# A change to a kernel

A Trainium2 kernel in raw Bass. Each change is traced through the code before it is run; then its result is given, and at the end why.

## The inputs

The reference program's inputs, by name, type and shape:

~~~text
x: float32 [2, 512, 128]
ctx_1024: float32 [2, 77, 128]
L0_attn_w_q: float32 [128, 64]
L0_attn_w_k: float32 [128, 64]
L0_attn_w_v1: float32 [128, 64]
L0_attn_w_v2: float32 [64, 128]
L0_xattn_Wq: float32 [128, 128]
L0_xattn_bq: float32 [128]
L0_xattn_Wk: float32 [128, 128]
L0_xattn_bk: float32 [128]
L0_xattn_Wv: float32 [128, 128]
L0_xattn_bv: float32 [128]
L0_xattn_Wp: float32 [128, 128]
L0_xattn_bp: float32 [128]
L0_ffn_rw1: float32 [128, 128]
L0_ffn_rb1: float32 [128]
L0_ffn_rw2: float32 [128, 8]
L0_ffn_rb2: float32 [8]
L0_ffn_ew1: float32 [8, 128, 256]
L0_ffn_eb1: float32 [8, 256]
L0_ffn_ew2: float32 [8, 256, 128]
L0_ffn_eb2: float32 [8, 128]
~~~

## The kernel

This version passes the check below.

~~~python
import concourse.bass as bass
from concourse import mybir
B, S, D = 2, 512, 128
P = 128
NT = S // P
KD = 64
TC = 77
NH, HD = 16, 8
HG = 4
NG = NH // HG
GR = HG * HD
REPS = 3
QR = REPS * GR
MR = 2 * HG
GK = HG * TC
NC = 3
CR = -(-GK // NC)
CROWS = [min(CR, GK - c * CR) for c in range(NC)]
NE, FH, TOPK = 8, 256, 2
FC = FH // P
NU = NE * FC
EPS = 1e-5
MASKED = -3.0e38
S1_ORDER = """S00 S01 M00 P10 M01 T00 S02 S10 M02 M10 A00 T01 S03 R00 M03 S11 M11 A01 R01 T02 T10 A02 R02 S12
 M12 T03 A10 R10 A03 R03 N00 N01 T11 S13 M13 A11 R11 N02 T12 X01 A12 Q00 R12 T13 Q01 A13 R13 Q02 Q03 L00 N10
 L01 N11 N12 X11"""
GROUP_ORDER = "00 01 02 03 10 11 12 13"
MORE_QUERIES = {1: [(1, 0)], 2: [(1, 1), (1, 2)], 3: [(1, 3)]}
PARTS2 = dict(a=["attend2:0"], b=["attend2:1"], c=["attend2:2", "den_copy"], d=["attend2:3"], e=["attend2:4"],
              f=["attend2:5", "num_copy"], T=["den_T", "den_inverse"], K=["den_back", "y_scale"],
              P=["project", "residual2"], N=["norm3:0", "norm3:1"], M=["norm3:2"],
              Z=["t_T:2", "t_copy:2", "t_lo"], R=["router", "router_tanh", "router_gate"],
              G=["logits", "top2:0", "tanh"], H=["top2:1"], W=["weights_T", "weights_copy", "weights_split"],
              x=["hidden:0", "silu:0"], y=["hidden:1", "silu:1"], z=["hidden:2", "silu:2"])
TAIL_FILL = {5: "a0 b0 c0 d0 e0 f0 T0", 6: "K0 P0 N0", 7: "M0", 8: "a1 Z0 b1 R0 c1 x0 G0 d1 H0 y0 e1 z0 f1 W0"}
NS = 3
C_ID, C_CAUSAL, C_HMASK, C_VMASK, C_IOTA = 0, 128, 256, 260, 272
C_PICK = 280
C_END = 288
X_WQ, X_WK, X_WV, X_WP = 0, 384, 768, 896
X_BQ, X_BV, X_BP, X_END = 1024, 1028, 1156, 1284
F_RW1, F_RW2, F_RB1, F_EB1, F_RB2, F_END = 0, 128, 136, 137, 153, 161
def schedule():
    out = []
    def add(b, *steps):
        for step in steps:
            name, _, i = step.partition(":")
            out.append((name, b, int(i or 0)))
    def tile1(k, b, n, what):
        steps = {"S": ("scores1",), "M": ("rowmax1", "exp1"), "T": ("probs_T", "probs_copy"),
                 "A": ("attend1",), "R": ("rowinv", "residual1", "stats1")}[what]
        add(b, *(f"{s}:{n}" for s in steps))
    units = [(int(u[0]), int(u[1])) for u in GROUP_ORDER.split()]
    def unit(k, name, i=0, per=1):
        if 0 <= k < len(units):
            b, j = units[k]
            out.append((name, b, per * j + i))
    def queries(b, j):
        add(b, f"query:{j}", f"query_hi:{j}", f"query_lo:{j}")
    def slot(k, *more):
        def scores(i):
            unit(k + 1, "scores2", i, NT)
            unit(k + 1, "rowmax2", i, NT)
        def probs(c):
            unit(k - 1, "keyscores2", c, NC)
            unit(k - 1, "exp2", c, NC)
        probs(0)
        scores(0)
        probs(1)
        scores(1)
        unit(k, "maxima_T")
        unit(k, "maxima_row")
        for at in more:
            queries(*at)
        scores(2)
        probs(2)
        scores(3)
        unit(k + 1, "max_split")
    add(0, "norm1:0", "norm1:1", "context_T", "context_copy", "keys", "keys_hi", "values")
    add(1, "norm1:1")
    add(0, "x_T:0", "x_copy:0", "keys_lo", "value_rows")
    add(1, "keys", "keys_hi", "keys_lo")
    add(0, "project1", "g_copy", "val_copy")
    for what in S1_ORDER.split():
        kind, b, n = what[0], int(what[1]), int(what[2])
        if kind == "P":
            add(b, "x_T:0", "x_copy:0", "values", "value_rows", "project1", "g_copy", "val_copy")
        elif kind == "N":
            add(b, f"norm2:{n}")
        elif kind == "X":
            add(b, "x_T:1", "x_copy:1")
        elif kind == "Q":
            queries(b, n)
        elif kind == "L":
            slot(n - 1)
        else:
            tile1(0, b, n, kind)
    for k in range(1, len(units) + 1):
        slot(k, *MORE_QUERIES.get(k, ()))
        for step in TAIL_FILL.get(k, "").split():
            add(int(step[-1]), *PARTS2[step[:-1]])
    def finish2(b):
        yield ["den_T", "den_inverse"]
        yield ["den_back", "y_scale"]
        yield ["project", "residual2"]
        for part in range(3):
            yield [f"norm3:{part}"]
        for part in "Z R x G H y z W".split():
            yield PARTS2[part]
    def experts(b):
        yield ["weight_row:0", "scale:0"]
        for u in range(NU):
            step = []
            if u + 1 < NU:
                if (u + 1) % FC == 0:
                    step.append(f"weight_row:{(u + 1) // FC}")
                step.append(f"scale:{u + 1}")
            if 3 <= u + 2 < NU:
                step += [f"hidden:{u + 2}", f"silu:{u + 2}"]
            step.append(f"expert:{u}")
            yield step
        yield ["y_copy", "finish", "add_rows"]
    first = list(experts(0))
    second = list(finish2(1)) + list(experts(1))
    for n in range(max(len(first), len(second))):
        for b, steps in ((0, first), (1, second)):
            if n < len(steps):
                add(b, *steps[n])
    return out
def uses(steps, kinds):
    count, use = [0] * B, {}
    for step, b, i in steps:
        if step in kinds:
            use[step, b, i] = count[b]
            count[b] += 1
    return use
def decoder_block(nc, x, ctx, consts, self_w, cross_w, bk_row, ffn_w, eb2, ew1, ew2, out):
    f32, f32r, bf16, u32, i32 = (mybir.dt.float32, mybir.dt.float32r, mybir.dt.bfloat16,
                                 mybir.dt.uint32, mybir.dt.int32)
    ALU, ACT, AX = mybir.AluOpType, mybir.ActivationFunctionType, mybir.AxisListType
    def sb(name, shape, dt=f32):
        return nc.alloc_sbuf_tensor(name, shape, dt)
    def sb2(name, shape, dt=f32):
        return [sb(f"{name}{b}", shape, dt) for b in range(B)]
    def sem(name):
        return nc.alloc_semaphore(name)
    def sem2(name):
        return [sem(f"{name}{b}") for b in range(B)]
    def r(ap):
        return ap.bitcast(f32r)
    x_sb = sb2("x_sb", [P, NT, D])
    cst = sb("cst", [P, C_END])
    ident = cst[:, C_ID:C_ID + P]
    ident_b = sb("ident_b", [P, P], bf16)
    causal_b = sb("causal_b", [P, P], bf16)
    selfw = sb("selfw", [KD, 4 * P])
    crossw = sb("crossw", [P, X_END])
    bkrow = sb("bkrow", [1, NG * QR + TC])
    ffnw = sb("ffnw", [P, F_END])
    eb2_sb = sb("eb2_sb", [NE, D])
    ctx_sb = sb("ctx_sb", [TC, B, D])
    w1_sb = sb("w1_sb", [P, NE, FH])
    w2_sb = sb("w2_sb", [P, NE, FC, D])
    w1_hi = sb("w1_hi", [P, NE, FH])
    w1_lo = sb("w1_lo", [P, NE, FH])
    stats = sb("stats", [P, 3, B, NT, 6])
    meanvar = sb("meanvar", [P, 3, B, NT, 2])
    ln_var = sb("ln_var", [P, 3, B, NT])
    ln_half = sb("ln_half", [P, 3, B, NT], i32)
    ln_root = sb("ln_root", [P, 3, 4, B, NT], i32)
    ln_tmp = sb("ln_tmp", [P, 3, 6, B, NT])
    xn = sb2("xn", [P, NT, D])
    a_sb = sb("a_sb", [P, P])
    w12 = sb("w12", [P, P])
    xT = sb2("xT", [P, S])
    gT = sb2("gT", [P, S])
    val = sb2("val", [P, NT, D])
    negmax = sb("negmax", [P, B, NT])
    rowsum = sb("rowsum", [P, B, NT])
    rowinv_sb = sb("rowinv", [P, B, NT])
    prob = [[sb(f"prob{b}_{i}", [P, (i + 1) * P]) for i in range(NT)] for b in range(B)]
    probT = [[sb(f"probT{b}_{i}", [P, (i + 1) * P]) for i in range(NT)] for b in range(B)]
    x1 = sb2("x1", [P, NT, D])
    x1b = sb2("x1b", [P, NT, D])
    ctxT = sb("ctxT", [P, B, HG, TC])
    k_split = sb2("k_split", [QR + MR, NG, TC])
    k_diag = sb2("k_diag", [QR + MR, NG, GK])
    v_rows = sb2("v_rows", [CR, NC, D])
    v_diag = sb2("v_diag", [CR, NC, D])
    ones_diag = sb("ones_diag", [CR, NC, GR])
    q_split = [[sb(f"q_split{b}_{j}", [QR + MR, S]) for j in range(NG)] for b in range(B)]
    max2 = sb("max2", [P, B, NG, NT, HG])
    max2_split = sb("max2_split", [P, B, NG, NT, MR])
    prob2 = [[sb(f"prob2_{b}_{n}", [P, S]) for n in range(NG * NC)] for b in range(B)]
    den_inv = sb("den_inv", [P, B, NT, NH])
    den_sb = [prob[b][NT - 1] for b in range(B)]
    num_sb = [probT[b][NT - 1] for b in range(B)]
    den_inv8, yT = val, gT
    x2 = x1b
    res = x_sb
    tT_hi = sb2("tT_hi", [P, S])
    tT_lo = sb2("tT_lo", [P, S])
    logits = sb("logits", [P, B, NT, NE])
    top8 = sb("top8", [P, B, NT, 8])
    top8_at = sb("top8_at", [P, B, NT, 8], u32)
    top_at = sb("top_at", [P, B, NT, TOPK])
    gap = sb("gap", [P, B, NT])
    gap_tanh = sb("gap_tanh", [P, B, NT])
    w_top = sb("w_top", [P, B, TOPK, NT])
    w_hot = sb("w_hot", [P, B, TOPK, NT, NE])
    w_part = sb("w_part", [P, B, TOPK, NT, NE])
    w_all = sb("w_all", [P, B, NT, NE])
    wT_split = sb2("wT_split", [32 + NE, S])
    pick = sb("pick", [32 + NE, NE])
    tT = [prob2[b][0] for b in range(B)]
    routT = [prob2[b][1] for b in range(B)]
    y_sb = [prob2[b][2] for b in range(B)]
    hid = [prob2[b][3:3 + NS] for b in range(B)]
    hidw = [prob2[b][3 + NS:3 + 2 * NS] for b in range(B)]
    wT = [prob2[b][3 + 2 * NS] for b in range(B)]
    out_sb = x1
    router_z, router_th = y_sb, [prob2[b][4 + 2 * NS] for b in range(B)]
    bank = [[nc.alloc_psum_tensor(f"bank{b}_{n}", [P, 512], f32) for n in range(4)] for b in range(B)]
    T, U, V, W = ([bank[b][n] for b in range(B)] for n in range(4))
    d_const, d_self, d_ctx, d_cross, d_bk, d_ffn, d_eb2, d_ew1, d_ew2, d_out = (
        sem(n) for n in ("d_const", "d_self", "d_ctx", "d_cross", "d_bk", "d_ffn", "d_eb2", "d_ew1",
                         "d_ew2", "d_out"))
    d_x = sem2("d_x")
    dve_step, pool_step, mask_ready, aw_mm, aw_ready, ctxT_mm, ctxT_ready, ones_ready, pick_ready, w1_ready = (
        sem(n) for n in ("dve_step", "pool_step", "mask_ready", "aw_mm", "aw_ready", "ctxT_mm",
                         "ctxT_ready", "ones_ready", "pick_ready", "w1_ready"))
    norm_ready, norm_T_mm, norm_T_ready = (sem2(n) for n in ("norm_ready", "norm_T_mm", "norm_T_ready"))
    g_mm, g_ready, v_mm, v_ready = (sem2(n) for n in ("g_mm", "g_ready", "v_mm", "v_ready"))
    k_mm, k_hi, k_lo, k_ready = (sem2(n) for n in ("k_mm", "k_hi", "k_lo", "k_ready"))
    v2_mm, v2_rows, v2_ready = (sem2(n) for n in ("v2_mm", "v2_rows", "v2_ready"))
    s_mm, s_max, p_ready = (sem2(n) for n in ("s_mm", "s_max", "p_ready"))
    pT_mm, pT_ready, o_mm, x1_ready, x1b_ready = (
        sem2(n) for n in ("pT_mm", "pT_ready", "o_mm", "x1_ready", "x1b_ready"))
    inv_ready, stat_ready, aggr_ready = (sem2(n) for n in ("inv_ready", "stat_ready", "aggr_ready"))
    q_mm, q_hi, vw_read = (sem2(n) for n in ("q_mm", "q_hi", "vw_read"))
    s2_mm, m_split, tu_mm, tu_read = (sem2(n) for n in ("s2_mm", "m_split", "tu_mm", "tu_read"))
    den_mm, num_mm, den_ready, num_ready, dT_mm, dinv_ready, rT_mm, yT_ready, wp_mm, x2_ready = (
        sem2(n) for n in ("den_mm", "num_mm", "den_ready", "num_ready", "dT_mm", "dinv_ready", "rT_mm", "yT_ready",
                          "wp_mm", "x2_ready"))
    res_ready, tT_hi_ready, tT_lo_ready, rout_tanh, rout_z, hid_mm, rout_ready, lg_mm, lg_ready, gap_ready, tanh_ready = (
        sem2(n) for n in ("res_ready", "tT_hi_ready", "tT_lo_ready", "rout_tanh", "rout_z", "hid_mm", "rout_ready", "lg_mm",
                          "lg_ready", "gap_ready", "tanh_ready"))
    w_ready, wT_mm, wT_full, wT_hi, wT_lo = (
        sem2(n) for n in ("w_ready", "wT_mm", "wT_full", "wT_hi", "wT_lo"))
    wb_mm, z_mm, silu_ready, hidw_ready, e_mm, y_ready, yo_mm, out_ready = (
        sem2(n) for n in ("wb_mm", "z_mm", "silu_ready", "hidw_ready", "e_mm", "y_ready", "yo_mm",
                          "out_ready"))
    SCHEDULE = schedule()
    vw_use = uses(SCHEDULE, ("query", "scores2"))
    tu_use = {at: n + 1 for at, n in uses(SCHEDULE, ("maxima_T", "keyscores2")).items()}
    x_rows = x.rearrange("b (t p) d -> p b t d", p=P)
    out_rows = out.rearrange("b (t p) d -> p b t d", p=P)
    with nc.Block() as block:
        @block.sync
        def _(sp):
            sp.dma_start(x_sb[0][:, :, :], x_rows[:, 0]).then_inc(d_x[0], 16)
            sp.dma_start(cst[:, :], consts).then_inc(d_const, 16)
            sp.dma_start(x_sb[1][:, :, :], x_rows[:, 1]).then_inc(d_x[1], 16)
            sp.dma_start(bkrow[:, :], bk_row).then_inc(d_bk, 16)
            sp.dma_start(w1_sb[:, :, :], ew1.rearrange("e d h -> d e h")).then_inc(d_ew1, 16)
            sp.dma_start(ffnw[:, :], ffn_w).then_inc(d_ffn, 16)
            sp.dma_start(eb2_sb[:, :], eb2).then_inc(d_eb2, 16)
            for b in range(B):
                sp.wait_ge(out_ready[b], 1)
                sp.dma_start(out_rows[:, b], out_sb[b][:, :, :]).then_inc(d_out, 16)
            sp.wait_ge(d_out, 16 * B)
        @block.gpsimd
        def _(pool):
            g = nc.gpsimd
            steps = [0]
            def link(ins):
                steps[0] += 1
                ins.then_inc(pool_step, 1)
                pool.wait_ge(pool_step, steps[0])
            for b in range(B):
                link(g.memset(k_split[b][QR:QR + MR, :, :], 1.0))
            for b in range(B):
                link(g.memset(wT_split[b][:, :], 0.0))
            pool.wait_ge(d_const, 16)
            g.tensor_copy(ident_b[:, :], ident).then_inc(mask_ready, 1)
            g.tensor_copy(causal_b[:, :], cst[:, C_CAUSAL:C_CAUSAL + P]).then_inc(mask_ready, 1)
            vmask = cst[0:CR, C_VMASK:C_VMASK + NC * HG]
            g.tensor_copy(ones_diag[:, :, :].rearrange("p c (h d) -> p (c h) d", d=HD),
                          vmask.unsqueeze(2).broadcast_to([CR, NC * HG, HD])).then_inc(ones_ready, 1)
            hmask = cst[0:QR + MR, C_HMASK:C_HMASK + HG]
            for b in range(B):
                pool.wait_ge(k_lo[b], 1)
                for j in range(NG):
                    g.tensor_tensor(
                        r(k_diag[b][:, j, :]).rearrange("p (h t) -> p h t", h=HG),
                        k_split[b][:, j, :].unsqueeze(1).broadcast_to([QR + MR, HG, TC]),
                        hmask.unsqueeze(2).broadcast_to([QR + MR, HG, TC]), ALU.mult).then_inc(k_ready[b], 1)
            for b in range(B):
                for c in range(NC):
                    k = CROWS[c]
                    pool.wait_ge(v2_rows[b], c + 1)
                    g.tensor_tensor(
                        v_diag[b][0:k, c, :].rearrange("p (j h d) -> p j h d", j=NG, h=HG),
                        v_rows[b][0:k, c, :].rearrange("p (j h d) -> p j h d", j=NG, h=HG),
                        vmask[0:k, c * HG:(c + 1) * HG].unsqueeze(1).unsqueeze(3)
                        .broadcast_to([k, NG, HG, HD]), ALU.mult).then_inc(v2_ready[b], 1)
            g.tensor_copy(r(pick[:, :]), cst[0:32 + NE, C_PICK:C_PICK + NE]).then_inc(pick_ready, 1)
            pool.wait_ge(d_ew1, 16)
            for e in range(NE):
                link(g.tensor_copy(r(w1_hi[:, e, :]), w1_sb[:, e, :]))
                g.tensor_tensor(r(w1_lo[:, e, :]), w1_sb[:, e, :], w1_hi[:, e, :],
                                ALU.subtract).then_inc(w1_ready, 1)
                if e % 4 == 3:
                    b = e // 4
                    pool.wait_ge(x1_ready[b], NT)
                    g.tensor_tensor(x1b[b][:, :, :], x1[b][:, :, :],
                                    crossw[:, X_BP:X_BP + D].unsqueeze(1).broadcast_to([P, NT, D]),
                                    ALU.add).then_inc(x1b_ready[b], 1)
            for b in range(B):
                pool.wait_ge(norm_ready[b], 3 * NT)
                g.tensor_tensor(res[b][:, :, :], x2[b][:, :, :], xn[b][:, :, :], ALU.add).then_inc(res_ready[b], 1)
        @block.scalar
        def _(act):
            a = nc.scalar
            act.dma_start(selfw[:, :], self_w).then_inc(d_self, 16)
            act.dma_start(ctx_sb[:, :, :], ctx.rearrange("b t d -> t b d")).then_inc(d_ctx, 16)
            act.dma_start(crossw[:, :], cross_w).then_inc(d_cross, 16)
            act.dma_start(w2_sb[:, :, :, :], ew2.rearrange("e (c h) d -> h e c d", h=P)).then_inc(d_ew2, 16)
            act.wait_ge(aw_mm, 1)
            a.activation(a_sb[:, :], T[1][:, 0:P], ACT.Copy, scale=float(KD) ** -0.5).then_inc(aw_ready, 1)
            a.activation(w12[:, :], T[1][:, P:2 * P], ACT.Copy).then_inc(aw_ready, 1)
            def x_copy(b, stage):
                act.wait_ge(norm_T_mm[b], stage + 1)
                a.activation(xT[b][:, :], T[b][:, :], ACT.Copy).then_inc(norm_T_ready[b], 1)
            def context_copy(b, _):
                act.wait_ge(ctxT_mm, 1)
                for n in range(B):
                    a.activation(ctxT[:, n, :, :], W[0][:, n * TC:(n + 1) * TC].unsqueeze(1)
                                 .broadcast_to([P, HG, TC]), ACT.Copy).then_inc(ctxT_ready, 1)
            def g_copy(b, _):
                act.wait_ge(g_mm[b], 1)
                a.activation(gT[b][:, :], T[b][:, :], ACT.Copy).then_inc(g_ready[b], 1)
            def keys_hi(b, _):
                act.wait_ge(k_mm[b], 1)
                a.activation(r(k_split[b][0:QR, :, :]),
                             W[b][0:QR, 0:GK].rearrange("p (j t) -> p j t", j=NG), ACT.Copy).then_inc(k_hi[b], 1)
            def exp1(b, n):
                i = NT - 1 - n
                act.wait_ge(s_max[b], n + 1)
                a.activation(prob[b][i][:, :], (V, U)[n % 2][b][:, 0:(i + 1) * P], ACT.Exp,
                             bias=negmax[:, b, i:i + 1], accum_out=rowsum[:, b, i:i + 1]).then_inc(p_ready[b], 1)
            def probs_copy(b, n):
                i = NT - 1 - n
                act.wait_ge(pT_mm[b], n + 1)
                a.activation(probT[b][i][:, :], W[b][:, 0:(i + 1) * P], ACT.Copy).then_inc(pT_ready[b], 1)
            def query_hi(b, j):
                act.wait_ge(q_mm[b], j + 1)
                a.activation(r(q_split[b][j][0:QR, :]), (V, W)[vw_use["query", b, j] % 2][b][0:QR, :],
                             ACT.Identity, bias=crossw[0:QR, X_BQ + j:X_BQ + j + 1]).then_inc(q_hi[b], 1)
            def maxima_row(b, j):
                n = tu_use["maxima_T", b, j]
                act.wait_ge(tu_mm[b], n)
                a.activation(r(q_split[b][j][QR:QR + MR, :]), (T, U)[n % 2][b][0:MR, :],
                             ACT.Copy).then_inc(tu_read[b], 1)
            def exp2(b, at):
                n, c = tu_use["keyscores2", b, at], at % NC
                act.wait_ge(tu_mm[b], n)
                a.activation(prob2[b][at][0:CROWS[c], :], (T, U)[n % 2][b][0:CROWS[c], :],
                             ACT.Exp, scale=float(HD) ** -0.5).then_inc(tu_read[b], 1)
            def den_copy(b, _):
                act.wait_ge(den_mm[b], 1)
                a.activation(den_sb[b][:, :], W[b][:, :], ACT.Copy).then_inc(den_ready[b], 1)
            def num_copy(b, _):
                act.wait_ge(num_mm[b], 1)
                a.activation(num_sb[b][:, :], V[b][:, :], ACT.Copy).then_inc(num_ready[b], 1)
            def t_copy(b, stage):
                act.wait_ge(norm_T_mm[b], stage + 1)
                a.activation(tT[b][:, :], T[b][:, :], ACT.Copy).then_inc(norm_T_ready[b], 1)
                a.activation(r(tT_hi[b][:, :]), T[b][:, :], ACT.Copy).then_inc(tT_hi_ready[b], 1)
            def router_tanh(b, _):
                act.wait_ge(d_ffn, 16)
                act.wait_ge(hid_mm[b], 1)
                a.activation(router_z[b][:, :], U[b][:, :], ACT.Identity,
                             bias=ffnw[:, F_RB1:F_RB1 + 1]).then_inc(rout_z[b], 1)
                act.wait_ge(rout_z[b], 1)
                a.activation(router_th[b][:, :], router_z[b][:, :], ACT.Tanh,
                             scale=0.5).then_inc(rout_tanh[b], 1)
            def tanh(b, _):
                act.wait_ge(gap_ready[b], 1)
                a.activation(gap_tanh[:, b, :], gap[:, b, :], ACT.Tanh, scale=0.5).then_inc(tanh_ready[b], 1)
            def weights_copy(b, _):
                act.wait_ge(wT_mm[b], 1)
                a.activation(wT[b][0:NE, :], V[b][0:NE, :], ACT.Copy).then_inc(wT_full[b], 1)
            def silu(b, u):
                act.wait_ge(z_mm[b], u + 1)
                if u >= NS:
                    act.wait_ge(hidw_ready[b], u - NS + 1)
                a.activation(hid[b][u % NS][:, :], (T, U)[u % 2][b][:, :], ACT.Silu,
                             bias=ffnw[:, F_EB1 + u:F_EB1 + u + 1]).then_inc(silu_ready[b], 1)
            def y_copy(b, _):
                act.wait_ge(e_mm[b], NU)
                a.activation(y_sb[b][:, :], W[b][:, :], ACT.Copy).then_inc(y_ready[b], 1)
            parts = dict(x_copy=x_copy, context_copy=context_copy, g_copy=g_copy, keys_hi=keys_hi, exp1=exp1,
                         probs_copy=probs_copy, query_hi=query_hi, maxima_row=maxima_row, exp2=exp2,
                         den_copy=den_copy, num_copy=num_copy, t_copy=t_copy, router_tanh=router_tanh,
                         tanh=tanh, weights_copy=weights_copy, silu=silu, y_copy=y_copy)
            for step, b, i in SCHEDULE:
                if step in parts:
                    parts[step](b, i)
        @block.vector
        def _(dve):
            v = nc.vector
            steps = [0]
            def mark(ins):
                steps[0] += 1
                ins.then_inc(dve_step, 1)
            def link(ins):
                mark(ins)
                dve.wait_ge(dve_step, steps[0])
            def row_stats(stage, b, t, src):
                v.bn_stats(stats[:, stage, b, t, :], src[:, t, :]).then_inc(stat_ready[b], 1)
            def reciprocal_root(stage, b, part):
                var, half, root = ln_var[:, stage, b], ln_half[:, stage, b], ln_root[:, stage, :, b]
                if part == 0:
                    link(v.tensor_scalar(var, meanvar[:, stage, b, :, 1], EPS, None, ALU.add))
                    link(v.tensor_scalar(half, var.bitcast(i32), 1, None, ALU.arith_shift_right))
                    link(v.tensor_scalar(root[:, 0], half, -1.0, float(0x5f3759df), ALU.mult, ALU.add))
                for k in ((0,), (1, 2))[part]:
                    y0, y1 = root[:, k].bitcast(f32), root[:, k + 1].bitcast(f32)
                    h0, h1 = ln_tmp[:, stage, 2 * k, b], ln_tmp[:, stage, 2 * k + 1, b]
                    link(v.scalar_tensor_tensor(h0, y0, -0.5, y0, ALU.mult, ALU.mult))
                    link(v.tensor_tensor(h1, h0, var, ALU.mult))
                    link(v.scalar_tensor_tensor(y1, h1, 1.5, y0, ALU.add, ALU.mult))
            def row_aggregates(stage, b):
                dve.wait_ge(stat_ready[b], NT * (stage + 1))
                for t in range(NT):
                    v.bn_aggr(meanvar[:, stage, b, t, :], stats[:, stage, b, t, :]).then_inc(aggr_ready[b], 1)
                dve.wait_ge(aggr_ready[b], NT * (stage + 1))
            def normalise(stage, b, src):
                if stage > 0:
                    dve.wait_ge(norm_T_mm[b], stage)
                for t in range(NT):
                    v.tensor_scalar(xn[b][:, t, :], src[:, t, :], meanvar[:, stage, b, t, 0:1],
                                    ln_root[:, stage, 3, b, t:t + 1].bitcast(f32), ALU.subtract,
                                    ALU.mult).then_inc(norm_ready[b], 1)
            def norm1(b, part):
                if part == 0:
                    for n in range(B):
                        dve.wait_ge(d_x[n], 16)
                        for t in range(NT):
                            row_stats(0, n, t, x_sb[n])
                    for n in range(B):
                        row_aggregates(0, n)
                    for k in range(2):
                        reciprocal_root(0, slice(0, B), k)
                else:
                    normalise(0, b, x_sb[b])
            def norm2(b, part):
                if part == 0:
                    row_aggregates(1, b)
                if part < 2:
                    reciprocal_root(1, b, part)
                else:
                    normalise(1, b, x1[b])
            def norm3(b, part):
                if part == 0:
                    dve.wait_ge(x2_ready[b], 1)
                    for t in range(NT):
                        row_stats(2, b, t, x2[b])
                    row_aggregates(2, b)
                if part < 2:
                    reciprocal_root(2, b, part)
                else:
                    normalise(2, b, x2[b])
            def val_copy(b, _):
                dve.wait_ge(v_mm[b], 1)
                v.tensor_copy(val[b][:, :, :], U[b][:, :].rearrange("p (t d) -> p t d", d=D)
                              ).then_inc(v_ready[b], 1)
            def keys_lo(b, _):
                dve.wait_ge(k_hi[b], 1)
                v.tensor_tensor(r(k_split[b][2 * GR:QR, :, :]),
                                W[b][2 * GR:QR, 0:GK].rearrange("p (j t) -> p j t", j=NG),
                                k_split[b][2 * GR:QR, :, :], ALU.subtract).then_inc(k_lo[b], 1)
            def value_rows(b, _):
                dve.wait_ge(d_cross, 16)
                dve.wait_ge(v2_mm[b], 1)
                for c in range(NC):
                    k = CROWS[c]
                    v.tensor_tensor(v_rows[b][0:k, c, :], V[b][0:k, c * D:(c + 1) * D],
                                    crossw[0:k, X_BV:X_BV + D], ALU.add).then_inc(v2_rows[b], 1)
            def rowmax1(b, n):
                i = NT - 1 - n
                dve.wait_ge(s_mm[b], n + 1)
                v.tensor_reduce(negmax[:, b, i:i + 1], (V, U)[n % 2][b][:, 0:(i + 1) * P], AX.X, ALU.max,
                                negate=True).then_inc(s_max[b], 1)
            def rowinv(b, n):
                i = NT - 1 - n
                dve.wait_ge(p_ready[b], n + 1)
                v.reciprocal(rowinv_sb[:, b, i:i + 1], rowsum[:, b, i:i + 1]).then_inc(inv_ready[b], 1)
            def residual1(b, n):
                i = NT - 1 - n
                dve.wait_ge(inv_ready[b], n + 1)
                dve.wait_ge(o_mm[b], n + 1)
                v.scalar_tensor_tensor(x1[b][:, i, :], T[b][:, i * P:(i + 1) * P],
                                       rowinv_sb[:, b, i:i + 1], x_sb[b][:, i, :], ALU.mult,
                                       ALU.add).then_inc(x1_ready[b], 1)
            def stats1(b, n):
                dve.wait_ge(x1_ready[b], n + 1)
                row_stats(1, b, NT - 1 - n, x1[b])
            def query_lo(b, j):
                dve.wait_ge(q_hi[b], j + 1)
                v.scalar_tensor_tensor(r(q_split[b][j][GR:2 * GR, :]),
                                       (V, W)[vw_use["query", b, j] % 2][b][GR:2 * GR, :],
                                       crossw[GR:2 * GR, X_BQ + j:X_BQ + j + 1],
                                       q_split[b][j][GR:2 * GR, :], ALU.add, ALU.subtract
                                       ).then_inc(vw_read[b], 1)
            def rowmax2(b, at):
                n, j, i = vw_use["scores2", b, at], at // NT, at % NT
                dve.wait_ge(s2_mm[b], at + 1)
                v.tensor_reduce(max2[:, b, j, i, :],
                                (V, W)[n % 2][b][:, 0:GK].rearrange("p (h t) -> p h t", h=HG), AX.X,
                                ALU.max, negate=True).then_inc(vw_read[b], 1)
            def max_split(b, j):
                dve.wait_ge(vw_read[b], vw_use["scores2", b, NT * j + NT - 1] + 1)
                hi, lo = max2_split[:, b, j, :, 0:HG], max2_split[:, b, j, :, HG:MR]
                link(v.tensor_copy(r(hi), max2[:, b, j, :, :]))
                v.tensor_tensor(r(lo), max2[:, b, j, :, :], hi, ALU.subtract).then_inc(m_split[b], 1)
            def den_inverse(b, _):
                dve.wait_ge(dT_mm[b], 1)
                link(v.reciprocal(den_inv[:, b, :, :],
                                  W[b][:, :].rearrange("p (t h d) -> p t h d", t=NT, d=HD)[:, :, :, 0]))
                v.tensor_copy(den_inv8[b][:, :, :].rearrange("p t (h d) -> p t h d", d=HD),
                              den_inv[:, b, :, :].unsqueeze(3).broadcast_to([P, NT, NH, HD])
                              ).then_inc(dinv_ready[b], 1)
            def y_scale(b, _):
                dve.wait_ge(rT_mm[b], 1)
                dve.wait_ge(num_ready[b], 1)
                v.tensor_tensor(yT[b][:, :], num_sb[b][:, :], W[b][:, :], ALU.mult).then_inc(yT_ready[b], 1)
            def residual2(b, _):
                dve.wait_ge(wp_mm[b], 1)
                dve.wait_ge(x1b_ready[b], 1)
                v.tensor_tensor(x2[b][:, :, :], x1b[b][:, :, :],
                                V[b][:, :].rearrange("p (t d) -> p t d", d=D), ALU.add).then_inc(x2_ready[b], 1)
            def t_lo(b, _):
                dve.wait_ge(tT_hi_ready[b], 1)
                v.tensor_tensor(r(tT_lo[b][:, :]), T[b][:, :], tT_hi[b][:, :],
                                ALU.subtract).then_inc(tT_lo_ready[b], 1)
            def router_gate(b, _):
                dve.wait_ge(rout_tanh[b], 1)
                dve.wait_ge(rout_z[b], 1)
                v.scalar_tensor_tensor(routT[b][:, :], router_th[b][:, :], 1.0, router_z[b][:, :], ALU.add,
                                       ALU.mult).then_inc(rout_ready[b], 1)
            def top2(b, part):
                lg = logits[:, b]
                if part == 0:
                    dve.wait_ge(d_ffn, 16)
                    dve.wait_ge(lg_mm[b], 1)
                    link(v.scalar_tensor_tensor(
                        lg, V[b][:, 0:NT * NE].rearrange("p (t e) -> p t e", e=NE), 0.5,
                        ffnw[:, F_RB2:F_RB2 + NE].unsqueeze(1).broadcast_to([P, NT, NE]), ALU.mult, ALU.add))
                    for t in range(NT):
                        mark(v.max(top8[:, b, t, :], lg[:, t, :]))
                    dve.wait_ge(dve_step, steps[0])
                    v.tensor_tensor(gap[:, b, :], top8[:, b, :, 1], top8[:, b, :, 0],
                                    ALU.subtract).then_inc(gap_ready[b], 1)
                    for t in range(NT):
                        mark(v.max_index(top8_at[:, b, t, :], top8[:, b, t, :], lg[:, t, :]))
                    dve.wait_ge(dve_step, steps[0])
                    mark(v.tensor_copy(top_at[:, b, :, :], top8_at[:, b, :, 0:TOPK]))
                    return
                dve.wait_ge(dve_step, steps[0])
                for k in range(TOPK):
                    mark(v.tensor_tensor(w_hot[:, b, k], cst[:, C_IOTA:C_IOTA + NE].unsqueeze(1)
                                         .broadcast_to([P, NT, NE]),
                                         top_at[:, b, :, k].unsqueeze(2).broadcast_to([P, NT, NE]),
                                         ALU.is_equal))
                dve.wait_ge(tanh_ready[b], 1)
                for k in range(TOPK):
                    mark(v.tensor_scalar(w_top[:, b, k, :], gap_tanh[:, b, :], (-0.5, 0.5)[k], 0.5,
                                         ALU.mult, ALU.add))
                dve.wait_ge(dve_step, steps[0])
                for k in range(TOPK):
                    mark(v.tensor_tensor(w_part[:, b, k], w_hot[:, b, k],
                                         w_top[:, b, k, :].unsqueeze(2).broadcast_to([P, NT, NE]), ALU.mult))
                dve.wait_ge(dve_step, steps[0])
                v.tensor_tensor(w_all[:, b], w_part[:, b, 0], w_part[:, b, 1], ALU.add).then_inc(w_ready[b], 1)
            def weights_split(b, _):
                dve.wait_ge(wT_full[b], 1)
                v.tensor_copy(r(wT_split[b][0:NE, :]), V[b][0:NE, :]).then_inc(wT_hi[b], 1)
                dve.wait_ge(wT_hi[b], 1)
                v.tensor_tensor(r(wT_split[b][32:32 + NE, :]), V[b][0:NE, :], wT_split[b][0:NE, :],
                                ALU.subtract).then_inc(wT_lo[b], 1)
            def scale(b, u):
                dve.wait_ge(silu_ready[b], u + 1)
                dve.wait_ge(wb_mm[b], u // FC + 1)
                if u >= NS:
                    dve.wait_ge(e_mm[b], u - NS + 1)
                v.tensor_tensor(hidw[b][u % NS][:, :], hid[b][u % NS][:, :], V[b][:, :],
                                ALU.mult).then_inc(hidw_ready[b], 1)
            def add_rows(b, _):
                dve.wait_ge(yo_mm[b], 1)
                dve.wait_ge(res_ready[b], 1)
                v.tensor_tensor(out_sb[b][:, :, :], res[b][:, :, :],
                                T[b][:, :].rearrange("p (t d) -> p t d", d=D), ALU.add).then_inc(out_ready[b], 1)
            parts = dict(norm1=norm1, norm2=norm2, norm3=norm3, val_copy=val_copy, keys_lo=keys_lo,
                         value_rows=value_rows, rowmax1=rowmax1, rowinv=rowinv, residual1=residual1,
                         stats1=stats1, query_lo=query_lo, rowmax2=rowmax2, max_split=max_split,
                         den_inverse=den_inverse, y_scale=y_scale, residual2=residual2, t_lo=t_lo, router_gate=router_gate,
                         top2=top2, weights_split=weights_split, scale=scale, add_rows=add_rows)
            for step, b, i in SCHEDULE:
                if step in parts:
                    parts[step](b, i)
        @block.tensor
        def _(pe):
            mm, tr = nc.tensor.matmul, nc.tensor.transpose
            def cols(i):
                return slice(i * P, (i + 1) * P)
            pe.wait_ge(d_self, 16)
            mm(T[1][:, 0:P], selfw[:, 0:P], selfw[:, P:2 * P], start=True, stop=True)
            mm(T[1][:, P:2 * P], selfw[:, 2 * P:3 * P], selfw[:, 3 * P:4 * P], start=True,
               stop=True).then_inc(aw_mm, 1)
            pe.wait_ge(d_const, 16)
            def x_T(b, stage):
                if stage == 0 and b == 1:
                    pe.wait_ge(aw_ready, 2)
                if stage == 1:
                    pe.wait_ge(x1_ready[b], NT)
                for t in range(NT):
                    pe.wait_ge(norm_ready[b], NT * stage + t + 1)
                    last = tr(T[b][:, cols(t)], xn[b][:, t, :], ident)
                last.then_inc(norm_T_mm[b], 1)
            def context_T(b, _):
                pe.wait_ge(d_ctx, 16)
                for n in range(B):
                    last = tr(W[0][:, n * TC:(n + 1) * TC], ctx_sb[:, n, :], ident[0:TC, 0:TC])
                last.then_inc(ctxT_mm, 1)
            def project1(b, _):
                pe.wait_ge(aw_ready, 2)
                pe.wait_ge(norm_T_ready[b], 1)
                mm(T[b][:, :], a_sb[:, :], xT[b][:, :], start=True, stop=True).then_inc(g_mm[b], 1)
                for t in range(NT):
                    last = mm(U[b][:, cols(t)], xT[b][:, cols(t)], w12[:, :], start=True, stop=True)
                last.then_inc(v_mm[b], 1)
            def keys(b, _):
                pe.wait_ge(d_cross, 16)
                pe.wait_ge(d_bk, 16)
                pe.wait_ge(ctxT_ready, B)
                for j in range(NG):
                    k_out = W[b][0:QR, j * TC:(j + 1) * TC]
                    mm(k_out, crossw[:, X_WK + j * QR:X_WK + (j + 1) * QR], ctxT[:, b, 0, :], start=True,
                       stop=False)
                    last = mm(k_out, bkrow[0:1, j * QR:(j + 1) * QR], bkrow[0:1, NG * QR:NG * QR + TC],
                              start=False, stop=True)
                last.then_inc(k_mm[b], 1)
            def values(b, _):
                flat = ctxT[:, b, :, :].rearrange("p h t -> p (h t)")
                for c in range(NC):
                    last = mm(V[b][0:CROWS[c], cols(c)], flat[:, c * CR:c * CR + CROWS[c]],
                              crossw[:, X_WV:X_WV + D], start=True, stop=True)
                last.then_inc(v2_mm[b], 1)
            def scores1(b, n):
                i = NT - 1 - n
                if n == 0:
                    pe.wait_ge(mask_ready, 2)
                    pe.wait_ge(g_ready[b], 1)
                    pe.wait_ge(v2_rows[b], NC)
                elif n == 1:
                    pe.wait_ge(v_ready[b], 1)
                else:
                    pe.wait_ge(p_ready[b], n - 1)
                sc = (V, U)[n % 2][b]
                mm(sc[:, 0:(i + 1) * P], gT[b][:, cols(i)], xT[b][:, 0:(i + 1) * P], start=True, stop=False)
                mm(sc[:, cols(i)], ident_b[:, :], causal_b[:, :], start=False, stop=True).then_inc(s_mm[b], 1)
            def probs_T(b, n):
                i = NT - 1 - n
                pe.wait_ge(p_ready[b], n + 1)
                if n > 0:
                    pe.wait_ge(pT_ready[b], n)
                else:
                    pe.wait_ge(k_lo[b], 1)
                for k in range(i + 1):
                    last = tr(W[b][:, cols(k)], prob[b][i][:, cols(k)], ident)
                last.then_inc(pT_mm[b], 1)
            def attend1(b, n):
                i = NT - 1 - n
                if n == 0:
                    pe.wait_ge(g_ready[b], 1)
                else:
                    pe.wait_ge(x1_ready[b], n)
                pe.wait_ge(pT_ready[b], n + 1)
                for k in range(i + 1):
                    last = mm(T[b][:, cols(i)], probT[b][i][:, cols(k)], val[b][:, k, :],
                              start=(k == 0), stop=(k == i))
                last.then_inc(o_mm[b], 1)
            def query(b, j):
                n = vw_use["query", b, j]
                if n >= 2:
                    pe.wait_ge(vw_read[b], n - 1)
                elif n == 0:
                    pe.wait_ge(p_ready[b], NT)
                    pe.wait_ge(norm_T_ready[b], 2)
                else:
                    pe.wait_ge(pT_ready[b], NT)
                mm((V, W)[n % 2][b][0:QR, :], crossw[:, X_WQ + j * QR:X_WQ + (j + 1) * QR], xT[b][:, :],
                   start=True, stop=True).then_inc(q_mm[b], 1)
            def scores2(b, at):
                n, j, i = vw_use["scores2", b, at], at // NT, at % NT
                pe.wait_ge(vw_read[b], vw_use["query", b, j] + 1)
                pe.wait_ge(vw_read[b], n - 1)
                pe.wait_ge(k_ready[b], j + 1)
                mm((V, W)[n % 2][b][:, 0:GK], r(q_split[b][j][0:QR, cols(i)]), r(k_diag[b][0:QR, j, :]),
                   start=True, stop=True).then_inc(s2_mm[b], 1)
            def maxima_T(b, j):
                n = tu_use["maxima_T", b, j]
                pe.wait_ge(m_split[b], j + 1)
                if n >= 3:
                    pe.wait_ge(tu_read[b], n - 2)
                for i in range(NT):
                    last = tr((T, U)[n % 2][b][0:MR, cols(i)], max2_split[:, b, j, i, :], ident)
                last.then_inc(tu_mm[b], 1)
            def keyscores2(b, at):
                n, j, c = tu_use["keyscores2", b, at], at // NC, at % NC
                if n >= 3:
                    pe.wait_ge(tu_read[b], n - 2)
                pe.wait_ge(tu_read[b], tu_use["maxima_T", b, j])
                mm((T, U)[n % 2][b][0:CROWS[c], :], r(k_diag[b][:, j, c * CR:c * CR + CROWS[c]]),
                   r(q_split[b][j][:, :]), start=True, stop=True).then_inc(tu_mm[b], 1)
            def attend2(b, part):
                c, dst = part % NC, (W, V)[part // NC]
                if part == 0:
                    pe.wait_ge(ones_ready, 1)
                    pe.wait_ge(vw_read[b], NG + NG * NT)
                    pe.wait_ge(tu_read[b], NG + NG * NC)
                if part == NC:
                    pe.wait_ge(v2_ready[b], NC)
                k = CROWS[c]
                for j in range(NG):
                    lhsT = v_diag[b][0:k, c, j * GR:(j + 1) * GR] if dst is V else ones_diag[0:k, c, :]
                    last = mm(dst[b][j * GR:(j + 1) * GR, :], lhsT, prob2[b][j * NC + c][0:k, :],
                              start=(c == 0), stop=(c == NC - 1), tile_position=(0, j * GR))
                if c == NC - 1:
                    last.then_inc((den_mm, num_mm)[part // NC][b], 1)
            def den_T(b, _):
                pe.wait_ge(den_ready[b], 1)
                for i in range(NT):
                    last = tr(W[b][:, cols(i)], den_sb[b][:, cols(i)], ident)
                last.then_inc(dT_mm[b], 1)
            def den_back(b, _):
                pe.wait_ge(dinv_ready[b], 1)
                for i in range(NT):
                    last = tr(W[b][:, cols(i)], den_inv8[b][:, i, :], ident)
                last.then_inc(rT_mm[b], 1)
            def project(b, _):
                pe.wait_ge(yT_ready[b], 1)
                for i in range(NT):
                    last = mm(V[b][:, cols(i)], yT[b][:, cols(i)], crossw[:, X_WP:X_WP + D], start=True,
                              stop=True)
                last.then_inc(wp_mm[b], 1)
            def router(b, _):
                pe.wait_ge(d_ffn, 16)
                pe.wait_ge(norm_T_ready[b], 3)
                mm(U[b][:, :], ffnw[:, F_RW1:F_RW1 + P], tT[b][:, :], start=True, stop=True).then_inc(hid_mm[b], 1)
            def logits_(b, _):
                pe.wait_ge(rout_ready[b], 1)
                pe.wait_ge(x2_ready[b], 1)
                for t in range(NT):
                    last = mm(V[b][:, t * NE:(t + 1) * NE], routT[b][:, cols(t)], ffnw[:, F_RW2:F_RW2 + NE],
                              start=True, stop=True)
                last.then_inc(lg_mm[b], 1)
            def weights_T(b, _):
                pe.wait_ge(w_ready[b], 1)
                for t in range(NT):
                    last = tr(V[b][0:NE, cols(t)], w_all[:, b, t, :], ident)
                last.then_inc(wT_mm[b], 1)
            def hidden(b, u):
                e, c = u // FC, u % FC
                h = slice(c * P, (c + 1) * P)
                if u == 0:
                    pe.wait_ge(tT_lo_ready[b], 1)
                elif u == 1:
                    pe.wait_ge(rout_z[b], 1)
                else:
                    pe.wait_ge(silu_ready[b], u - 1)
                pe.wait_ge(w1_ready, e + 1)
                z = (T, U)[u % 2][b][:, :]
                mm(z, r(w1_hi[:, e, h]), r(tT_hi[b][:, :]), start=True, stop=False)
                mm(z, r(w1_lo[:, e, h]), r(tT_hi[b][:, :]), start=False, stop=False)
                mm(z, r(w1_hi[:, e, h]), r(tT_lo[b][:, :]), start=False, stop=True).then_inc(z_mm[b], 1)
            def weight_row(b, e):
                if e == 0:
                    pe.wait_ge(pick_ready, 1)
                    pe.wait_ge(wT_lo[b], 1)
                    pe.wait_ge(d_eb2, 16)
                    mm(W[b][:, :], eb2_sb[:, :], wT[b][0:NE, :], start=True, stop=False)
                else:
                    pe.wait_ge(hidw_ready[b], FC * e)
                mm(V[b][:, :], r(pick[:, e:e + 1]).broadcast_to([32 + NE, P]), r(wT_split[b][:, :]), start=True,
                   stop=True).then_inc(wb_mm[b], 1)
            def expert(b, u):
                e, c = u // FC, u % FC
                pe.wait_ge(d_ew2, 16)
                pe.wait_ge(hidw_ready[b], u + 1)
                mm(W[b][:, :], w2_sb[:, e, c, :], hidw[b][u % NS][:, :], start=False,
                   stop=(u == NU - 1)).then_inc(e_mm[b], 1)
            def finish(b, _):
                pe.wait_ge(y_ready[b], 1)
                for i in range(NT):
                    last = tr(T[b][:, cols(i)], y_sb[b][:, cols(i)], ident)
                last.then_inc(yo_mm[b], 1)
            parts = dict(x_T=x_T, t_T=x_T, context_T=context_T, project1=project1, keys=keys,
                         values=values, scores1=scores1, probs_T=probs_T, attend1=attend1, query=query,
                         scores2=scores2, maxima_T=maxima_T, keyscores2=keyscores2, attend2=attend2,
                         den_T=den_T, den_back=den_back, project=project, router=router, logits=logits_,
                         weights_T=weights_T, hidden=hidden, weight_row=weight_row, expert=expert,
                         finish=finish)
            for step, b, i in SCHEDULE:
                if step in parts:
                    parts[step](b, i)
def kernel(**inputs):
    import numpy as np
    import concourse.bacc as bacc
    from concourse.bass_utils import run_bass_kernel_spmd
    a = {k: np.ascontiguousarray(v) for k, v in inputs.items()}
    row = np.arange(P)
    causal = np.where(row[None, :] > row[:, None], MASKED, 0.0)
    hrow = np.where(row < QR, (row % GR) // HD, (row - QR) % HG)
    hmask = hrow[:, None] == np.arange(HG)[None, :]
    pair = np.arange(NC)[None, :] * CR + row[:, None]
    vmask = ((pair // TC)[:, :, None] == np.arange(HG)[None, None, :]).reshape(P, NC * HG)
    iota = np.tile(np.arange(NE)[None, :], (P, 1))
    pick = (row % 32)[:, None] == np.arange(NE)[None, :]
    consts = np.concatenate([np.eye(P), causal, hmask, vmask, iota, pick], 1).astype(np.float32)
    def rep(w):
        parts = [w[..., j * GR:(j + 1) * GR] for j in range(NG) for _ in range(REPS)]
        return np.concatenate(parts, -1)
    def across(v):
        return np.tile(v[None, :], (P, 1))
    self_w = np.concatenate([a["L0_attn_w_q"].T, a["L0_attn_w_k"].T, a["L0_attn_w_v1"].T,
                             a["L0_attn_w_v2"]], 1)
    bq = np.concatenate([rep(a["L0_xattn_bq"]).reshape(NG, QR).T, np.zeros((P - QR, NG), np.float32)], 0)
    cross_w = np.concatenate([rep(a["L0_xattn_Wq"].T), rep(a["L0_xattn_Wk"].T), a["L0_xattn_Wv"].T,
                              a["L0_xattn_Wp"].T, bq, across(a["L0_xattn_bv"]), across(a["L0_xattn_bp"])], 1)
    bk_row = np.concatenate([rep(a["L0_xattn_bk"]), np.ones(TC, np.float32)])[None, :]
    ffn_w = np.concatenate([a["L0_ffn_rw1"], a["L0_ffn_rw2"], a["L0_ffn_rb1"][:, None],
                            a["L0_ffn_eb1"].reshape(NU, P).T, across(a["L0_ffn_rb2"])], 1)
    arrays = {"x": a["x"], "ctx": a["ctx_1024"], "consts": consts, "self_w": self_w, "cross_w": cross_w,
              "bk_row": bk_row, "ffn_w": ffn_w, "eb2": a["L0_ffn_eb2"], "ew1": a["L0_ffn_ew1"],
              "ew2": a["L0_ffn_ew2"]}
    arrays = {k: np.ascontiguousarray(v) for k, v in arrays.items()}
    nc = bacc.Bacc("TRN2", target_bir_lowering=False, num_devices=1)
    aps = [nc.dram_tensor(f"in_{k}", v.shape, mybir.dt.float32, kind="ExternalInput").ap()
           for k, v in arrays.items()]
    out = nc.dram_tensor("out", (B, S, D), mybir.dt.float32, kind="ExternalOutput").ap()
    decoder_block(nc, *aps, out)
    result = run_bass_kernel_spmd(nc, [{f"in_{k}": v for k, v in arrays.items()}], core_ids=[0])
    return result.results[0]["out"]
~~~

## The check

Each version is built for the chip and then run in the instruction-level simulator with its race detector on. The run must end, and the outputs must be finite and agree with the reference within bounds. A version can fail by a data race, a semaphore race, a deadlock, NaN or inf, wrong values, a read of memory that it has not written, or a refusal by the build. The simulator fills memory that was never written with NaN and refuses most reads of bytes that still belong to an earlier tile.

## Change 1, to the kernel above

~~~diff
--- before.py
+++ after.py
@@ -25,7 +25,7 @@
  M12 T03 A10 R10 A03 R03 N00 N01 T11 S13 M13 A11 R11 N02 T12 X01 A12 Q00 R12 T13 Q01 A13 R13 Q02 Q03 L00 N10
  L01 N11 N12 X11"""
 GROUP_ORDER = "00 01 02 03 10 11 12 13"
-MORE_QUERIES = {1: [(1, 0)], 2: [(1, 1), (1, 2)], 3: [(1, 3)]}
+MORE_QUERIES = {1: [(1, 0), (1, 1)], 2: [(1, 2), (1, 3)]}
 PARTS2 = dict(a=["attend2:0"], b=["attend2:1"], c=["attend2:2", "den_copy"], d=["attend2:3"], e=["attend2:4"],
               f=["attend2:5", "num_copy"], T=["den_T", "den_inverse"], K=["den_back", "y_scale"],
               P=["project", "residual2"], N=["norm3:0", "norm3:1"], M=["norm3:2"],
@@ -70,12 +70,14 @@
         scores(1)
         unit(k, "maxima_T")
         unit(k, "maxima_row")
-        for at in more:
-            queries(*at)
+        for b, j in more:
+            add(b, f"query:{j}")
         scores(2)
         probs(2)
         scores(3)
         unit(k + 1, "max_split")
+        for b, j in more:
+            add(b, f"query_hi:{j}", f"query_lo:{j}")
     add(0, "norm1:0", "norm1:1", "context_T", "context_copy", "keys", "keys_hi", "values")
     add(1, "norm1:1")
     add(0, "x_T:0", "x_copy:0", "keys_lo", "value_rows")
~~~

### Trace

1. The diff, in order.
 - `MORE_QUERIES`: the batch 1 queries move from slots 1, 2, 2, 3 to slots 1, 1, 2, 2. This touches V[1], W[1], `vw_use` and `vw_read[1]`.
 - In `slot`, `queries(*at)` becomes only `add(b, f"query:{j}")` at the old place, before `scores(2)`.
 - After `max_split`, a new loop adds `query_hi` and `query_lo`. This touches `q_hi[1]`, `q_split[1][j]`, and the order on ScalarE and VectorE. No shape, buffer or instruction is new.

2. Names. Does the loop's `b, j` disturb a closure? `scores` and `probs` take `i` and `c`; `unit` binds its own `b, j`; `add` takes `b` as an argument. Slots -1 and 0 pass no `more`. `queries` stays in use for Q00 to Q03, so batch 0 still gets adjacent triples. Closed.

3. Use numbers. Slot k issues `scores2` for unit k+1: slot 1 gives (0,2), slot 2 gives (0,3), slot 3 gives (1,0). For batch 1 the PE order is therefore query 0, 1, 2, 3 as n = 0..3, then `scores2` at = 0..15 as n = 4..19. Banks by `(V, W)[n % 2]`: queries take V, W, V, W; at 0 takes V; at 15 takes W.

4. `vw_read[1]` says only how many reads are done, so must VectorE's order equal that numbering? Its batch 1 order is `query_lo` 0, 1 (end of slot 1), 2, 3 (end of slot 2), then `rowmax2` 0..15 from slot 3. Of the reads that `vw_read` counts, the delayed lows cross only batch 0 `rowmax2`, which count on `vw_read[0]`. The orders agree: read n brings the count to n+1. Had a query stayed in slot 3 the delay would have crossed batch 1 `rowmax2`; the new table has no entry 3.

5. Bank reuse on PE.
 - Query 0 (V): `p_ready[b], NT` covers all `exp1` reads of V and U, and `norm_T_ready[b], 2` covers xT.
 - Query 1 (W): `pT_ready[b], NT` covers all `probs_copy` reads of W; `keys_lo`'s reads were covered by `k_lo` in `probs_T`.
 - Query 2 (V): `vw_read >= 1`, the low of query 0. Query 3 (W): `vw_read >= 2`, the low of query 1.
 - at 0, n = 4 (V): `vw_read >= 3`, the low of query 2. at 15, n = 19 (W): `vw_read >= 18`, the read of n = 17.
 Every overwrite waits on the previous reader of its bank.

6. Could the ScalarE read of a bank outlast the wait on `vw_read`? `query_lo` begins with `dve.wait_ge(q_hi[b], j + 1)`, and `q_hi` fires on completion of `query_hi`, so each low read follows the high read. This also keeps ScalarE and VectorE off one bank together: `query_hi:1` may read W while `query_lo:0` reads V, which the Trainium skill's PSUM page allows, since collisions are per bank and quadrant.

7. With two queries issued before the first high, does `q_mm` still name the right one? `query_hi` j waits `q_mm >= j+1`. PE matmuls complete in program order, as the TensorE page states, so a count already at 2 still implies query 0 landed. A larger count meets the wait harmlessly.

8. Cycles. Slot 2's query 2 needs slot 1's `query_lo:0`. On VectorE that stands behind `max_split` of (0,2), which needs the slot 1 `scores(3)`; PE issues that before slot 2. On ScalarE `query_hi:0` stands behind `exp2` of `probs(2)`, also fed by slot 1 PE work. Slot 3's first `scores2` of (1,0) needs three lows, all queued by the end of slot 2. Slot 1's query 0 needs X11's copy, queued before slot 1. Every wait points backwards in the schedule, so no cycle forms.

9. `q_split[1][j]` consumers. `scores2` waits `vw_read >= vw_use[query]+1`, and at 0 its `n - 1` = 3; j = 1 starts at n = 8 with 7, so both halves of rows 0:96 are written. `maxima_row` fills rows 96:104, and `keyscores2` waits `tu_read` at `tu_use["maxima_T", ...]`, with the query rows already ordered by the earlier `scores2` on PE.

10. Totals and first T/U uses. `attend2` waits `vw_read >= NG + NG * NT` = 20, and 4 + 16 reads arrive. `maxima_T` (1,0) is n = 1 (U), and the next use is T; both are freed by query 0's waits, which still precede on PE. `max_split` for (1,0) waits `vw_use` of at 3, n = 7, so 8; four lows and four maxima give exactly 8.

11. Weighing. No fault was met. The riskiest access is query 2's overwrite of V[1] with its low now deferred; `pe.wait_ge(vw_read[b], n - 1)` closes it, because batch 1's read order still matches its use order. The forecast is a pass, with only the timing altered.

Verdict before the run: it passes the check (chance of passing: 96 in 100).

### Result

The version passed the check.

## Why change 1 passed

A near version failed with a data race:

~~~text
PsumBankConflict: PSUM bank conflict (core 0): PE WRITE(bank1_3) and the earlier Activation READ(bank1_3) both use PSUM bank 7, partitions 0-31, and nothing orders them: the earlier instruction is Activation instruction #53 and engine PE is only synchronized with Activation instructions through #50.
Prior Instruction I-235 : ACT Activation wait:S[q_mm1]>=4 out=[dt.float32r@q_split1_3_set:[[512, 96], [1, 512]]] in=[dt.float32@bank1_3_set:[[512, 96], [1, 512]], dt.float32@crossw_set+1027:[[1284, 96], [1, 1]], 1, 0] func=ActivationFunctionType.Identity  update:S[q_hi1]++1
[cut]
~~~

From that version to this one:

~~~diff
--- before.py
+++ after.py
@@ -26,5 +26,5 @@
  L01 N11 N12 X11"""
 GROUP_ORDER = "00 01 02 03 10 11 12 13"
-MORE_QUERIES = {1: [(1, 0), (1, 1)], 2: [(1, 2)], 3: [(1, 3)]}
+MORE_QUERIES = {1: [(1, 0), (1, 1)], 2: [(1, 2), (1, 3)]}
 PARTS2 = dict(a=["attend2:0"], b=["attend2:1"], c=["attend2:2", "den_copy"], d=["attend2:3"], e=["attend2:4"],
               f=["attend2:5", "num_copy"], T=["den_T", "den_inverse"], K=["den_back", "y_scale"],
~~~

The danger is that `vw_read[b]` only counts reads, while `vw_use` assigns the numbers in schedule order of `query` and `scores2`. Putting `query_hi`/`query_lo` at the end of a slot delays a batch 1 query's read. That is harmless only if no batch 1 `rowmax2` runs on VectorE between the query and its `query_lo`.

Slots 1 and 2 issue `scores2` for units (0,2) and (0,3), which count on `vw_read[0]`. So `MORE_QUERIES = {1: [(1, 0), (1, 1)], 2: [(1, 2), (1, 3)]}` puts all four batch 1 lows ahead of the first batch 1 `rowmax2` in slot 3, and `pe.wait_ge(vw_read[b], n - 1)` then means what it says.

The near version kept `3: [(1, 3)]`. Slot 3 issues unit (1,0), so query 3 becomes n = 5 there, between `scores2` 1 and 2, and W[1] is its bank. All four `rowmax2` precede its low. `scores2` 3 (n = 7, W[1]) waits for 6, which three lows and `rowmax2` 0 to 2 supply. PE may then write `bank1_3` while the `query_hi` read, I-235 with `wait:S[q_mm1]>=4`, is unordered. The PE instruction is not named; `scores2` 3 is likely.

On a chip. No chip run of this version is shown, and a pass in the simulator leaves that open.

The trace in hindsight. The forecast was right. Step 4 decided it: it derived the batch 1 VectorE order and named the slot 3 entry as the case that would break; the near version's conflict on `bank1_3` bears that out. Step 6 closed the ScalarE read through `q_hi`, and step 10 gave 8 for `max_split` of (1,0): four lows plus four maxima. Step 9 is loose but holds: at 4 is n = 8 and waits for 7. Step 10's "both are freed by query 0's waits" is terse but true: `p_ready[b], NT` covers U through `exp1`, and `norm_T_ready[b], 2` covers T, whose last reader is the stage 1 `x_copy`.

To carry over. When reads behind a counting semaphore are moved later, list the reader engine's order per batch and check that it still equals the order used to number them; one later reader that overtakes makes the count vouch for a read not yet done.
